# A change to a kernel

A Trainium2 kernel in raw Bass. Each change is traced through the code before it is run; then its result is given, and at the end why.

## The inputs

From the reference program:

~~~python
kernel_name = 'mk_xattn_ffn_d4_seqx_r8_13dc83'
~~~

The reference program's inputs, by name, type and shape:

~~~text
x: float32 [16, 64, 128]
ctx_1024: float32 [16, 64, 128]
mask_BxSxS2_ik0: int32 [16, 64, 64]
L0_ffn_ln_scale: float32 [128]
L0_ffn_ln_bias: float32 [128]
L0_ffn_attn_w: float32 [128, 128]
L0_ffn_attn_b: float32 [128]
L0_ffn_gate_w: float32 [8, 128]
L0_ffn_w1: float32 [8, 128, 512]
L0_ffn_b1: float32 [8, 512]
L0_ffn_w2: float32 [8, 512, 128]
L0_ffn_b2: float32 [8, 128]
L0_ffn_next_w: float32 [128, 128]
L0_ffn_next_b: float32 [128]
L1_xattn_Wq: float32 [128, 128]
L1_xattn_bq: float32 [128]
L1_xattn_Wk: float32 [128, 128]
L1_xattn_bk: float32 [128]
L1_xattn_Wv: float32 [128, 128]
L1_xattn_bv: float32 [128]
L1_xattn_Wo: float32 [128, 128]
L1_xattn_bo: float32 [128]
L1_ffn_w_gate: float32 [16, 128]
L1_ffn_w1_e: float32 [16, 64, 128]
L1_ffn_w3_e: float32 [16, 64, 128]
L1_ffn_w2_e: float32 [16, 128, 64]
L1_ffn_w1_s: float32 [128, 128]
L1_ffn_w3_s: float32 [128, 128]
L1_ffn_w2_s: float32 [128, 128]
L2_ffn_Wq: float32 [16, 128, 64]
L2_ffn_Wk: float32 [16, 128, 64]
L2_ffn_Wv: float32 [16, 8, 128, 64]
L2_ffn_Wo: float32 [16, 8, 64, 128]
L2_ffn_Wsel_v: float32 [16, 8, 128]
L2_ffn_Wsel_o: float32 [16, 8, 128]
L2_ffn_ln1_g: float32 [128]
L2_ffn_ln1_b: float32 [128]
L2_ffn_ln2_g: float32 [128]
L2_ffn_ln2_b: float32 [128]
L2_ffn_W1: float32 [128, 512]
L2_ffn_b1: float32 [512]
L2_ffn_W2: float32 [512, 128]
L2_ffn_b2: float32 [128]
L3_xattn_W_kv: float32 [128, 256]
L3_xattn_b_kv: float32 [256]
L3_xattn_W_q: float32 [128, 128]
L3_xattn_b_q: float32 [128]
L3_xattn_W_o: float32 [128, 128]
L3_xattn_b_o: float32 [128]
L3_ffn_Wg: float32 [128, 16]
L3_ffn_bg: float32 [16]
L3_ffn_w1: float32 [16, 128, 128]
L3_ffn_b1: float32 [16, 1]
L3_ffn_w2: float32 [16, 128, 128]
L3_ffn_b2: float32 [16, 1]
L3_ffn_w3: float32 [16, 128, 128]
L3_ffn_b3: float32 [16, 1]
~~~

## The kernel

This version passes the check below. Parts that the changes do not touch are left out, as marked.

~~~python
from contextlib import ExitStack
import concourse.bass as bass
from concourse import mybir
F32 = mybir.dt.float32
BF16 = mybir.dt.bfloat16
F32R = mybir.dt.float32r
I32 = mybir.dt.int32
ALU = mybir.AluOpType
ACT = mybir.ActivationFunctionType
AX = mybir.AxisListType
P = 128
T = 8
S = 64
TOK = 1024
# ... lines 15 to 25 left out
WB = dict(wq1=128, wq1p=128, wk1=128, wk1p=128, wv1=128, wo1=128, wk3=128, wv3=128, wq3=128, wo3=128,
          w_gate=16, wsel=256, W1=512, W2=512, wg_pad=240)
# ... lines 28 to 48 left out
LN_ROWS = [0, 1, 0, 1, 0, 1, 0, 1, 1, 0, 1]
COLUMNS_OF = [0, 2, 3, 4, 5, 6, 7, 9, 10]
ACC_COUNT = {}
_n = 0
# ... lines 53 to 58 stand in the diff
        jobs.append((name, banks, reads))
    def attention(i):
        for t in range(T + 1):
            if t < T:
# ... lines 63 to 94 stand in the diff
            job(f"U.{c}", 2, 1)
        if c == L1_LAG:
# ... lines 97 to 108 stand in the diff
            job(f"{m}{n}.0", 2, 1)
    job("s.0", 2, 1)
# ... lines 111 to 128 left out
                job(f"gt2.{(hp + 1) // 2}", 1, 1)
            job(f"o.{hp + 1}")
# ... lines 131 to 146 stand in the diff
            job(f"h1.{e + 1}", 2, 1)
# ... lines 148 to 155 left out
def build(nc, io):
    with ExitStack() as ctx:
# ... lines 158 to 164 left out
        def sem(name):
            return ctx.enter_context(nc.semaphore(name))
        X = sb("X", [P, T, P])
        XN, XN_r = sb_twice("XN", [P, T, P], 2)
        XT, XT_r = sb_twice("XT", [P, TOK], 2)
        ctxT = sb("ctxT_sb", [P, TOK])
# ... lines 171 to 173 left out
        KT = sb("KT", [P, TOK])
        QT = sb("QT", [P, TOK])
        PB = sb("PB", [P, 3, TOK])
# ... lines 177 to 199 left out
        (big,), (big_r,) = sb_twice("big", [P, 6, TOK])
        psum = ctx.enter_context(nc.psum_tensor("psum", [P, 4, 1024], F32))
        ACC = psum[:, 3, :]
        mx, rsum = mx2[:, 0, :], rsum2[:, 0, :]
        def col(name, i=0, n=1):
            at = COL_AT[name][0]
            return cols[:, at + i:at + i + n]
        def row(name):
            at, n = ROW_AT[name]
            return rows[:, at:at + n]
        def const(name):
            at, n = CONST_AT[name]
            return consts[:, at:at + n]
        def weight(name):
            at, n = WB_AT[name]
            return wb[:, at:at + n]
        def half(x, p):
            return x[:, 512 * p:512 * p + 512]
        def over(x, n, at=1):
            shape = list(x.shape)
            shape.insert(at, n)
            return x.unsqueeze(at).broadcast_to(shape)
        ident = const("ident")
        causal = bmask[:, 0:64]
# ... lines 224 to 227 left out
        attn_w = stage[:, 8192:8320]
        next_w = stage[:, 8320:8448]
        XAT = big[:, 5, :]
        SG = [QT[:, :], KT[:, :]]
        HID = [KX[i // 2][:, i % 2, :, :].rearrange("p h k -> p (h k)") for i in range(4)]
        X_hi, X_lo = PT_r[0][:, :], PT_r[1][:, :]
        w_l1_lo = stage_r[:, L1_AT:L1_AT + L1W].rearrange("p (m c n) -> p m c n", m=3, c=9)
        w_l1_hi = [big_r[:, 2 * m:2 * m + 2, :].rearrange("p a n -> p (a n)")[:, 0:9 * 128]
                   .rearrange("p (c n) -> p c n", c=9) for m in range(2)]
        w_l1 = stage[:, L1_AT:L1_AT + L1W].rearrange("p (m c n) -> p m c n", m=3, c=9)
        w_qkv = [stage[:, 1536 * i:1536 * (i + 1)] for i in range(2)]
        w_o = [stage[:, 3072 + 1024 * i:3072 + 1024 * (i + 1)] for i in range(2)]
        GVO = big[:, 0:2, :].rearrange("p a (t v g) -> p (a t) v g", t=4, v=2)
        YG = [big[:, 2, :], big[:, 3, :]]
        AT = [big[:, 4, :], big[:, 5, :]]
        ROTQ = XT[0][:, :]
        ROTK = ON[:, :, :].rearrange("p t n -> p (t n)")
        w_qkv_hi = [k[:, :, :, :].rearrange("p b h k -> p (b h k)")[:, 0:1536] for k in KX_r]
        w_qkv_lo = [stage_r[:, 1536 * i:1536 * (i + 1)] for i in range(2)]
        X2_hi = PT_r[1][:, :]
        X2_lo = ctxR_r[:, :, :].rearrange("p t n -> p (t n)")
# ... lines 249 to 251 left out
        w_l3_hi = [big_r[:, 2 * m:2 * m + 2, :].rearrange("p a (e n) -> p (a e) n", n=P) for m in range(2)]
# ... lines 253 to 279 left out
        dve_step = sem("dve_step")
# ... lines 281 to 283 left out
        xn_ready = [sem(f"xn_ready{p}") for p in range(2)]
        kx_ready = sem("kx_ready")
        vx_ready = sem("vx_ready")
        k_ready = sem("k_ready")
        q_ready = sem("q_ready")
        at_exp = sem("at_exp")
        at_out = sem("at_out")
# ... lines 291 to 293 left out
        gates_ready = sem("gates_ready")
# ... lines 295 to 302 stand in the diff
        v_ready = sem("v_ready")
# ... lines 304 to 318 left out
        def slot(name):
            return psum[:, slot_of[name], :]
        def take(pe, name):
            if read_before[name]:
                pe.wait_ge(slot_read[slot_of[name]], read_before[name])
            return slot(name)
        def full(name):
            return slot_full[slot_of[name]]
        def read(name):
            return slot_read[slot_of[name]]
        def wait_full(eng, name, banks=2):
            eng.wait_ge(slot_full[slot_of[name]], full_before[name] + banks)
        def wait_read(eng, name, reads=1):
            eng.wait_ge(slot_read[slot_of[name]], read_before[name] + reads)
# ... lines 333 to 360 left out
        def _(pool):
# ... lines 362 to 420 left out
            def rope2_sum(hp, m):
                wait_read(pool, f"{'qk'[m]}a.{hp}")
                wait_read(pool, f"{'qk'[m]}b.{hp}")
                dst, rot = (QT[:, :], ROTQ) if m == 0 else (KT[:, :], ROTK)
# ... lines 425 to 463 left out
        def _(act):
            act.dma_start(ctxT[:, :], io["ctxT"]).then_inc(ld_ctxT, 16)
# ... lines 466 to 470 left out
            act.dma_start(stage[:, 0:L0W], io["w_l0"]).then_inc(ld_l0, 16)
# ... lines 472 to 485 stand in the diff
                for t in range(T + 1):
                    if t == 3 and upper_parts:
                        act.wait_ge(ld_l1 if i == 1 else ld_l3, 16)
                    if upper_parts and 3 <= t < 3 + len(upper_parts):
                        upper(*upper_parts[t - 3])
                    if t < T:
                        wait_read(act, f"s{i}.{t}")
                        act.activation(PB[:, t % 3, :], PB[:, t % 3, :], ACT.Exp, scale=8.0 ** -0.5)\
                            .then_inc(at_exp, 1)
                    if t >= 1:
                        u = t - 1
                        if u >= 2:
                            act.wait_ge(acc_full, ACC_COUNT[f"att{i}"] + u - 1)
                        for p in range(2):
                            wait_full(act, f"p{i}.{u}", p + 1)
                            act.activation(half(PT[u % 2], p), half(slot(f"p{i}.{u}"), p), ACT.Copy)\
                                .then_inc(read(f"p{i}.{u}"), 1)
                    if i != 0 and t == 7:
                        out_columns(i, 0)
            def out_columns(i, p):
                wait_full(act, f"ot{i}.{p}", 1)
                act.activation(half(OC, p), slot(f"ot{i}.{p}")[:, 0:512], ACT.Copy).then_inc(read(f"ot{i}.{p}"), 1)
            def gate_columns(name, out):
                wait_full(act, name, 1)
                act.activation(out, slot(name)[0:96, 0:512].bitcast(BF16), ACT.Copy).then_inc(read(name), 1)
# ... lines 511 to 523 stand in the diff
                for c in range(4):
                    f = slice(128 * c, 128 * c + 128)
                    ins = act.activation(big[:, 2 + t % 2, f], slot(f"h.{t}")[:, f], ACT.Gelu,
                                         bias=col("b1_0", 4 * t + c))
                ins.then_inc(read(f"h.{t}"), 1)
# ... lines 529 to 533 left out
            columns(2)
            attention(1, [(w_l1_hi[m], w_l1[:, m]) for m in range(2)])
            out_columns(1, 1)
# ... lines 537 to 545 stand in the diff
            for c in range(9):
                if c >= 2:
                    wait_read(act, f"U.{c - 2}")
                for p in range(2):
                    wait_full(act, f"G.{c}", p + 1)
                    act.activation(half(SG[c % 2], p), half(slot(f"G.{c}"), p), ACT.Silu)\
                        .then_inc(read(f"G.{c}"), 1)
                if c == L1_LAG:
                    gate_columns("gt1", GT[:, :])
            columns(4)
            split_qkv(0)
            wait_read(act, "s2")
            act.activation(PB[:, 0, :], PB[:, 0, :], ACT.Exp, scale=128.0 ** -0.5).then_inc(at_exp, 1)
            split_qkv(1)
# ... lines 560 to 568 stand in the diff
            def numerators(hp):
                wait_read(act, f"s.{hp}")
                act.activation(PB[:, hp % 2, :], PB[:, hp % 2, :], ACT.Exp, scale=64.0 ** -0.5).then_inc(s_exp, 1)
            numerators(0)
            for hp in range(HP):
                for p in range(2):
                    wait_full(act, f"pt.{hp}", p + 1)
                    act.activation(half(PT[0], p), half(slot(f"pt.{hp}"), p), ACT.Copy).then_inc(read(f"pt.{hp}"), 1)
# ... lines 577 to 589 left out
            for p in range(2):
                wait_full(act, "k3", p + 1)
                act.activation(half(KT, p), half(slot("k3"), p), ACT.Identity, bias=col("bk3"))\
                    .then_inc(read("k3"), 1)
            columns(6, col("ln1_g"), col("ln1_b"))
            for c in range(4):
                wait_full(act, f"f.{c}")
                act.activation(big[:, c, :], slot(f"f.{c}"), ACT.Relu, bias=col("b1_2", c)).then_inc(read(f"f.{c}"), 1)
            columns(7)
            for p in range(2):
                wait_full(act, "q3", p + 1)
                act.activation(half(QT, p), half(slot("q3"), p), ACT.Identity, bias=col("bq3"))\
                    .then_inc(read("q3"), 1)
# ... lines 603 to 611 stand in the diff
                if m == 1 and e >= 2:
# ... lines 613 to 615 left out
                act.activation(A1[e % 2] if m == 1 else A2[e % 4], slot(name), ACT.Relu,
                               bias=row(f"b{m}_3")[:, e:e + 1]).then_inc(read(name), 1)
# ... lines 618 to 627 left out
        def _(dve):
# ... lines 629 to 633 left out
            def stats_of(l, src, p):
                q = slice(4 * p, 4 * p + 4)
                for t in range(4 * p, 4 * p + 4):
                    ins = dve.bn_stats(stats[:, t, :], src[:, t, :])
                settle(ins)
                for t in range(4 * p, 4 * p + 4):
                    ins = dve.bn_aggr(meanvar[:, t, :], stats[:, t, :])
                settle(ins)
                dve.tensor_scalar(vareps[:, q], meanvar[:, q, 1], EPS, None, ALU.add).then_inc(ln_var[p], 1)
            def scale(l, src, p):
# ... lines 644 to 667 left out
            def lower(dst, src, hi, n):
                dve.wait_ge(ff_hi, n)
                dve.tensor_tensor(dst, src, hi.bitcast(F32), ALU.subtract).then_inc(ff_lo, 1)
            def attention(i, after, lower_parts=()):
                for t in range(T + 2):
                    if lower_parts and 4 <= t < 4 + len(lower_parts):
                        lower(*lower_parts[t - 4])
                    if t < T:
                        name = f"s{i}.{t}"
                        wait_full(dve, name)
                        if t >= 3:
                            wait_full(dve, f"p{i}.{t - 3}")
                        sc = slot(name).rearrange("p (h k) -> p h k", h=H)
                        m = mx2[:, t % 2, :]
                        settle(dve.tensor_reduce(m, sc, AX.X, ALU.max))
                        dve.tensor_tensor(PB[:, t % 3, :].rearrange("p (h k) -> p h k", h=H), sc,
                                          over(m, S, 2), ALU.subtract).then_inc(read(name), 1)
                    if t >= 2:
                        u = t - 2
                        dve.wait_ge(acc_full, ACC_COUNT[f"att{i}"] + u + 1)
                        o = ACC[:, 512 * (u % 2):512 * (u % 2) + 144].rearrange("p (h d) -> p h d", h=H)
                        r = rsum2[:, u % 2, :]
                        settle(dve.reciprocal(r, o[:, :, 8]))
                        dve.tensor_tensor(ON[:, u, :].rearrange("p (h d) -> p h d", h=H), o[:, :, 0:8],
                                          over(r, 8, 2), ALU.mult).then_inc(at_out, 1)
                        if i == 0:
                            dve.wait_ge(at_out, u + 1)
                            ins = dve.tensor_tensor(X[:, u, :], X[:, u, :], ON[:, u, :], ALU.add)
                            if u in (3, 7):
# ... lines 697 to 704 stand in the diff
                        for j in range(2):
                            rows_j = slice(64 * j, 64 * j + 64)
                            dve.tensor_tensor(
                                VX[v][rows_j, 8 * n + 4 * m:8 * n + 4 * m + 4, :, j, 0:8],
# ... lines 709 to 733 stand in the diff
                    stats_of(l, X, 0)
                attention(i, {8: first}, lower_parts)
# ... lines 736 to 743 stand in the diff
                settle(dve.tensor_copy(dst(1), rest))
                settle(dve.tensor_tensor(rest, rest, dst(1), ALU.subtract))
                dve.tensor_copy(dst(2), rest).then_inc(gates_ready, 1)
            def ranks(v, n, lt, work, work2, out):
                a, b = over(v, n, 2), over(v, n, 3)
# ... lines 749 to 757 left out
            for j in range(2):
# ... lines 759 to 772 stand in the diff
            scale(2, XN[1], 1)
# ... lines 774 to 776 left out
            dve.tensor_scalar(maskB[:, :, :], maskI, 0.0, HIDDEN, ALU.is_equal, ALU.mult).then_inc(mask_ready, 1)
            def experts_out(p):
                dve.wait_ge(acc_full, ACC_COUNT["eo"] + 4 * p + 4)
                dve.tensor_tensor(half(OC, p).rearrange("p (t n) -> p t n", t=4),
                                  half(ACC, p).rearrange("p (t n) -> p t n", t=4),
                                  over(col("b2_0", 4 * p, 4), P, 2), ALU.add).then_inc(acc_read, 1)
            def add_next(p):
                wait_full(dve, f"nx.{p}", 1)
                dve.tensor_tensor(rows_of(ON, p), slot(f"nx.{p}")[:, 0:512].rearrange("p (t n) -> p t n", t=4),
                                  over(row("next_b"), 4), ALU.add).then_inc(read(f"nx.{p}"), 1)
                dve.wait_ge(nx_gelu, p + 1)
                settle(dve.tensor_tensor(rows_of(X, p), rows_of(X, p), rows_of(ON, p), ALU.add))
                stats_of(3, X, p)
            experts_out(0)
            add_next(0)
# ... lines 792 to 803 stand in the diff
            gsum = small[:, 192:224].rearrange("p (t g) -> p t g", t=T)
# ... lines 805 to 853 left out
            s2 = slot("s2").rearrange("p (t k) -> p t k", t=T)
            p2 = PB[:, 0, :].rearrange("p (t k) -> p t k", t=T)
            settle(dve.tensor_reduce(mx[:, 0:8], s2, AX.X, ALU.max))
            dve.tensor_tensor(p2, s2, over(mx[:, 0:8], P, 2), ALU.subtract).then_inc(read("s2"), 1)
# ... lines 858 to 860 left out
            for t in range(T):
                wait_full(dve, "o2", t // 4 + 1)
                ins = dve.scalar_tensor_tensor(out=X[:, t, :], in0=slot("o2")[:, 128 * t:128 * t + 128],
                                               scalar=rsum[:, t:t + 1], in1=X[:, t, :], op0=ALU.mult, op1=ALU.add)
                if t % 4 == 3:
                    ins.then_inc(read("o2"), 1)
                    wait_read(dve, "o2", t // 4 + 1)
                    stats_of(6, X, t // 4)
# ... lines 869 to 874 stand in the diff
                wait_full(dve, name)
                if hp >= 1:
                    dve.wait_ge(roped, 2 * hp)
                dst = ((QT[:, :], ROTQ), (KT[:, :], ROTK))[m][n]
                v = lambda x: x.rearrange("p (b k) -> p b k", k=S)
                dve.tensor_tensor(v(dst), v(slot(name)), over(const(("cos2", "sin2")[n]), 16), ALU.mult)\
                    .then_inc(read(name), 1)
# ... lines 882 to 885 left out
            def top2(hp, part):
                s2 = GVO[:, :, :, 16 * hp:16 * hp + 16].rearrange("p t v (j e) -> p (t v) j e", j=2)
                src, out = (s2, first) if part < 3 else (left, eq)
# ... lines 889 to 924 left out
            def gate_values(hp, t):
# ... lines 926 to 929 left out
                dve.tensor_tensor(YG[t % 2].rearrange("p (g v) -> p g v", v=64),
                                  slot(name).rearrange("p (g v) -> p g v", v=64),
                                  over(GVO[:, t, 0, 16 * hp:16 * hp + 16], 64, 2), ALU.mult)\
                    .then_inc(read(name), 1)
            def gate_outputs(hp, e):
# ... lines 935 to 938 left out
                    wait_read(dve, f"o.{hp}", 2)
# ... lines 940 to 947 stand in the diff
            wait_read(dve, "gs.1")
# ... lines 949 to 979 left out
            for p in range(2):
# ... lines 981 to 984 left out
                settle(dve.tensor_tensor(rows_of(X, p), rows_of(X, p), rows_of(XN[1], p), ALU.add))
                stats_of(9, X, p)
            for p in range(2):
# ... lines 988 to 995 stand in the diff
            rowgate = small[:, 256:384].rearrange("p (t e) -> p t e", t=T)
# ... lines 997 to 1003 stand in the diff
                if e >= 2:
                    wait_full(dve, f"h2.{e - 2}")
                settle(dve.tensor_copy(A1_hi[e % 2], A1[e % 2]))
                dve.tensor_tensor(A1_lo[e % 2], A1[e % 2], A1_hi[e % 2].bitcast(F32), ALU.subtract)\
                    .then_inc(a1_parts, 1)
            dve.tensor_scalar(logits, slot("lg")[:, 0:128], col("bg"), None, ALU.add).then_inc(read("lg"), 1)
            wait_read(dve, "lg")
            settle(dve.tensor_reduce(mx[:, 0:2], by_batch, AX.X, ALU.max))
            dve.tensor_tensor(by_batch, by_batch, over(mx[:, 0:2], S, 2), ALU.subtract).then_inc(l3_shift, 1)
# ... lines 1013 to 1039 left out
            for e in range(16):
# ... lines 1041 to 1046 left out
                dve.tensor_tensor(A3[e % 2], A2[e % 4], slot(f"E3.{e}"), ALU.mult)\
                    .then_inc(read(f"E3.{e}"), 1)
# ... lines 1049 to 1053 left out
            ins.then_inc(x_final, 1)
        @block.tensor
# ... lines 1056 to 1076 stand in the diff
                pe.matmul(out, w[0], x[1], start=False, stop=True, skip_group_check=True)
                return pe.matmul(out, w[0], x[0], start=False, stop=True, skip_group_check=True)
            def columns_of(parts, at, n):
                return [x[:, at:at + n] for x in parts]
            def project_parts(name, w, x):
# ... lines 1082 to 1089 stand in the diff
                    s = take(pe, name)
# ... lines 1091 to 1097 left out
            def attention(i, q, wait_q, mask, v):
                for t in range(T + 2):
# ... lines 1100 to 1124 left out
                    if t >= 2:
# ... lines 1126 to 1129 left out
                        if u >= 2:
                            pe.wait_ge(at_out, 8 * ATT[i] + u - 1)
                        for hp in range(HP):
                            for bb in range(2):
                                at = 512 * (u % 2) + 18 * hp
                                ins = pe.matmul(ACC[64 * bb:64 * bb + 64, at:at + 18],
# ... lines 1136 to 1146 stand in the diff
                        project_outputs(i, 0)
            def turned_outputs(i, p):
                name = f"ot{i}.{p}"
                s = take(pe, name)
                pe.wait_ge(at_out, 8 * ATT[i] + 4 * p + 4)
# ... lines 1152 to 1175 left out
            def accumulate(x, w, first, last):
                for t in range(T):
                    ins = pe.matmul(ACC[:, 128 * t:128 * t + 128], x[:, 128 * t:128 * t + 128], w,
                                    start=first and t % 4 == 0, stop=True, skip_group_check=True)
                    if last and t == 3:
# ... lines 1181 to 1205 stand in the diff
                    done(ins, name)
                if t >= 1:
                    u = t - 1
                    wait_read(pe, f"h.{u}")
                    for c in range(4):
                        ins = pe.matmul(ACC[:, 128 * u:128 * u + 128], w2_0[:, u, c, :],
                                        big[:, 2 + u % 2, 128 * c:128 * c + 128], start=c == 0, stop=c == 3)
                    ins.then_inc(acc_full, 1)
                if t in (6, 8):
                    p = (t - 6) // 2
# ... lines 1216 to 1234 stand in the diff
                    for m in range(2):
                        project_parts(f"{'GU'[m]}.{c}", (w_l1_hi[m][:, c, :], w_l1_lo[:, m, c, :]), (X_hi, X_lo))
# ... lines 1237 to 1242 left out
                u = c - L1_LAG - 1
# ... lines 1244 to 1253 stand in the diff
                    ins = pe.matmul(s[:, c], XT[0][:, c], ctxT[:, c], start=False, stop=True,
                                    skip_group_check=True)
                done(ins, "s2")
            s = take(pe, "p2")
# ... lines 1258 to 1265 left out
            for t in range(T):
                if t % 4 == 0:
                    wait_read(pe, "p2", t // 4 + 1)
                c = slice(128 * t, 128 * t + 128)
# ... lines 1270 to 1279 stand in the diff
                                    start=True, stop=True)
                    if t % 2 == 1:
                        done(ins, f"gs.{g}")
# ... lines 1283 to 1329 left out
            def project_out(hp, e):
# ... lines 1331 to 1337 stand in the diff
            scores2(0)
# ... lines 1339 to 1343 left out
            for hp in range(HP):
# ... lines 1345 to 1363 left out
                if hp < HP - 1:
                    if hp % 2 == 1:
                        output_gates((hp + 1) // 2)
# ... lines 1367 to 1375 stand in the diff
                for c in range(4):
                    ins = pe.matmul(ACC[:, 128 * t:128 * t + 128], big[:, c, 128 * t:128 * t + 128],
# ... lines 1378 to 1397 stand in the diff
                if e < 15:
                    project_parts(f"h1.{e + 1}", w3(0, e + 1), (X_hi, X_lo))
# ... lines 1400 to 1415 left out
def kernel(**inputs):
# ... lines 1417 to 1437 left out
    arrays["cols"] = pack(COLS, dict(
        ln_scale=column("L0_ffn_ln_scale"), ln_bias=column("L0_ffn_ln_bias"), attn_b=column("L0_ffn_attn_b"),
        b1_0=a["L0_ffn_b1"].reshape(8, 4, P).transpose(2, 0, 1).reshape(P, 32),
        b2_0=a["L0_ffn_b2"].T,
        bq1=column("L1_xattn_bq"), bq1p=column("L1_xattn_bq")[partner1],
        bk1=column("L1_xattn_bk"), bk1p=column("L1_xattn_bk")[partner1],
# ... lines 1444 to 1451 left out
    wg_pad = np.zeros((P, 240), f32)
    wg_pad[:, 112:128] = a["L3_ffn_Wg"]
    wsel = np.stack([a["L2_ffn_Wsel_v"], a["L2_ffn_Wsel_o"]]).transpose(3, 0, 1, 2).reshape(P, 256)
    arrays["wb"] = pack(WB, dict(
        wq1=a["L1_xattn_Wq"].T, wq1p=a["L1_xattn_Wq"][partner1].T,
        wk1=a["L1_xattn_Wk"].T, wk1p=a["L1_xattn_Wk"][partner1].T,
        wv1=a["L1_xattn_Wv"].T, wo1=a["L1_xattn_Wo"].T,
        wk3=W_kv[:, :, 0].reshape(P, P), wv3=W_kv[:, :, 1].reshape(P, P),
        wq3=a["L3_xattn_W_q"], wo3=a["L3_xattn_W_o"], w_gate=a["L1_ffn_w_gate"].T, wsel=wsel,
        W1=a["L2_ffn_W1"], W2=a["L2_ffn_W2"].reshape(4, P, P).transpose(1, 0, 2).reshape(P, 512),
        wg_pad=wg_pad))
# ... lines 1463 to 1485 left out
    turned = (d % 64 < 32)[:, None]
    sign2 = np.where(d % 32 < 16, -1, 1)[:, None]
    lower = lambda n: np.tile(np.tri(n, n, -1).reshape(1, n * n), (P, 1))
    arrays["consts"] = pack(CONSTS, dict(
        ident=np.eye(P), cos1=np.cos(ang1), sin1=np.sin(ang1) * sign1,
# ... lines 1491 to 1500 left out
        for half in range(2):
# ... lines 1502 to 1519 left out
~~~

## The check

Each version is built for the chip and then run in the instruction-level simulator with its race detector on. The run must end, and the outputs must be finite and agree with the reference within bounds. A version can fail by a data race, a semaphore race, a deadlock, NaN or inf, wrong values, a read of memory that it has not written, or a refusal by the build. The simulator fills memory that was never written with NaN and refuses most reads of bytes that still belong to an earlier tile.

## Change 1, to the kernel above

~~~diff
--- before.py
+++ after.py
@@ -53,6 +53,10 @@
 for _name, _k in (("att0", T), ("eo", T), ("att1", T), ("l1", 10), ("l2", 65), ("ff", 2), ("att3", T), ("l3", 17)):
     ACC_COUNT[_name] = _n
     _n += _k
+FF_PARTS, _n = {}, 0
+for _name, _k in (("w1", 2), ("x1", 2), ("x2", 2), ("w3", 4), ("x3", 2), ("end", 0)):
+    FF_PARTS[_name] = _n
+    _n += _k
 def psum_plan():
     jobs = []
     def job(name, banks=2, reads=2):
@@ -63,32 +67,37 @@
                 job(f"s{i}.{t}", 2, 1)
             if t >= 1:
                 job(f"p{i}.{t - 1}")
-            if i == 0 and t == 4:
-                job("k1a")
-                job("k1b")
+            if i == 0 and t in (3, 4):
+                job(f"k1{'ab'[t - 3]}")
             if i != 0 and t == 7:
                 job(f"ot{i}.0", 1, 1)
             if i != 0 and t == 8:
                 job(f"out{i}.0", 1, 1)
-    job("x.0")
+    def columns(n, p):
+        job(f"x.{n}.{p}", 1, 1)
+    columns(0, 0)
+    columns(0, 1)
     attention(0)
-    job("x.1")
-    job("xa")
     for t in range(T):
+        if t % 4 == 0:
+            columns(1, t // 4)
+            job(f"xa.{t // 4}", 1, 1)
         job(f"h.{t}", 1, 1)
         if t == 6:
             job("nx.0", 1, 1)
     job("nx.1", 1, 1)
     job("v1.0", 2, 4)
     job("v1.1", 2, 4)
-    job("x.2")
+    columns(2, 0)
     job("qa")
     job("qb")
+    columns(2, 1)
     attention(1)
     job("ot1.1", 1, 1)
     job("out1.1", 1, 1)
-    job("x.3")
+    columns(3, 0)
     job("rt", 1, 1)
+    columns(3, 1)
     for c in range(9 + L1_LAG):
         if c < 9:
             job(f"G.{c}")
@@ -97,12 +106,14 @@
             job("gt1", 1, 1)
         if L1_LAG <= c < 8 + L1_LAG:
             job(f"E1.{c - L1_LAG}", 2, 1)
-    job("x.4")
+    columns(4, 0)
     job("s2", 2, 1)
+    columns(4, 1)
     job("p2")
     job("o2")
-    job("x.5")
+    columns(5, 0)
     job("gs.0", 2, 1)
+    columns(5, 1)
     job("gs.1", 2, 1)
     for m in "qk":
         for n in "ab":
@@ -131,16 +142,20 @@
     job("k3")
     job("v3.0", 2, 4)
     job("v3.1", 2, 4)
-    job("x.6")
+    columns(6, 0)
     for c in range(4):
         job(f"f.{c}", 2, 1)
-    job("x.7")
+        if c == 1:
+            columns(6, 1)
+    columns(7, 0)
     job("q3")
+    columns(7, 1)
     attention(3)
     job("ot3.1", 1, 1)
     job("out3.1", 1, 1)
-    job("x.8")
+    columns(8, 0)
     job("lg", 1, 1)
+    columns(8, 1)
     job("h1.0", 2, 1)
     for e in range(16 + L3_LAG):
         if e < 15:
@@ -295,8 +310,6 @@
         ff_hi = sem("ff_hi")
         ff_lo = sem("ff_lo")
         a1_parts = sem("a1_parts")
-        x2_hi = sem("x2_hi")
-        x2_lo = sem("x2_lo")
         qkv_hi = sem("qkv_hi")
         qkv_lo = sem("qkv_lo")
         roped = sem("roped")
@@ -472,14 +485,18 @@
             for bb in range(2):
                 act.dma_start(ctxR[64 * bb:64 * bb + 64, :, :],
                               io["ctx"][8 * bb:8 * bb + 8].rearrange("t s d -> s t d")).then_inc(ld_ctxR, 16)
-            def columns(n, scale=None, bias=None):
+            def columns(n, scale=None, bias=None, hi=None):
                 for p in range(2):
-                    wait_full(act, f"x.{n}", p + 1)
-                    out, src = half(XT[n % 2], p), half(slot(f"x.{n}"), p)
+                    name = f"x.{n}.{p}"
+                    wait_full(act, name, 1)
+                    out, src = half(XT[n % 2], p), slot(name)[:, 0:512]
                     if scale is None:
-                        act.activation(out, src, ACT.Copy).then_inc(read(f"x.{n}"), 1)
+                        act.activation(out, src, ACT.Copy).then_inc(read(name), 1)
                     else:
-                        act.activation(out, src, ACT.Identity, scale=scale, bias=bias).then_inc(read(f"x.{n}"), 1)
+                        act.activation(out, src, ACT.Identity, scale=scale, bias=bias).then_inc(read(name), 1)
+                    if hi is not None:
+                        wait_read(act, name)
+                        upper(half(hi, p), out)
             def upper(dst, src):
                 act.activation(dst, src, ACT.Copy).then_inc(ff_hi, 1)
             def attention(i, upper_parts=()):
@@ -511,13 +528,15 @@
             columns(0)
             attention(0)
             act.wait_ge(ld_small, 48)
-            columns(1, col("ln_scale"), col("ln_bias"))
-            for p in range(2):
-                wait_full(act, "xa", p + 1)
-                act.activation(half(XAT, p), half(slot("xa"), p), ACT.Identity, bias=col("attn_b"))\
-                    .then_inc(read("xa"), 1)
-            act.wait_ge(vx_ready, 1)
             for t in range(T):
+                if t % 4 == 0:
+                    p = t // 4
+                    wait_full(act, f"x.1.{p}", 1)
+                    act.activation(half(XT[1], p), slot(f"x.1.{p}")[:, 0:512], ACT.Identity, scale=col("ln_scale"),
+                                   bias=col("ln_bias")).then_inc(read(f"x.1.{p}"), 1)
+                    wait_full(act, f"xa.{p}", 1)
+                    act.activation(half(XAT, p), slot(f"xa.{p}")[:, 0:512], ACT.Identity, bias=col("attn_b"))\
+                        .then_inc(read(f"xa.{p}"), 1)
                 wait_full(act, f"h.{t}", 1)
                 if t >= 2:
                     act.wait_ge(acc_full, ACC_COUNT["eo"] + t - 1)
@@ -537,9 +556,7 @@
             def split_qkv(hp):
                 act.wait_ge(ld_qkv[hp % 2], 16 * (hp // 2 + 1))
                 act.activation(w_qkv_hi[hp % 2], w_qkv[hp % 2], ACT.Copy).then_inc(qkv_hi, 1)
-            columns(3)
-            wait_read(act, "x.3", 2)
-            upper(X_hi, XT[1][:, :])
+            columns(3, hi=X_hi)
             wait_full(act, "rt", 1)
             act.activation(SC[:, :, :], slot("rt")[:, 0:128].rearrange("p (t e) -> p t e", t=T),
                            ACT.Sigmoid).then_inc(read("rt"), 1)
@@ -560,9 +577,7 @@
             for p in range(2):
                 wait_full(act, "p2", p + 1)
                 act.activation(half(PT[0], p), half(slot("p2"), p), ACT.Copy).then_inc(read("p2"), 1)
-            columns(5)
-            wait_read(act, "x.5", 2)
-            act.activation(X2_hi, XT[1][:, :], ACT.Copy).then_inc(x2_hi, 1)
+            columns(5, hi=X2_hi)
             for g in range(2):
                 wait_full(act, f"gs.{g}")
                 act.activation(big[:, g, :], slot(f"gs.{g}"), ACT.Sigmoid).then_inc(read(f"gs.{g}"), 1)
@@ -603,9 +618,7 @@
             attention(3, [(w_l3_hi[m][:, 8 * n:8 * n + 8, :], w_l3[:, m, 8 * n:8 * n + 8, :])
                           for m in range(2) for n in range(2)])
             out_columns(3, 1)
-            columns(8)
-            wait_read(act, "x.8", 2)
-            upper(X_hi, XT[0][:, :])
+            columns(8, hi=X_hi)
             def relu(m, e):
                 name = f"h{m}.{e}"
                 wait_full(act, name)
@@ -697,8 +710,8 @@
                                 settle(ins)
                     if t in after:
                         after[t]()
-            def values(i, bias, v):
-                for n in range(2):
+            def values(i, bias, v, parts=(0, 1)):
+                for n in parts:
                     name = f"v{i}.{n}"
                     for m in range(2):
                         wait_full(dve, name, m + 1)
@@ -709,25 +722,27 @@
                                 half(slot(name), m)[rows_j].rearrange("p (b h j d) -> p b h j d", b=4, h=HP, j=2)[:, :, :, j, :],
                                 over(bias[rows_j].rearrange("p (h j d) -> p h j d", h=HP, j=2)[:, :, j, :], 4),
                                 ALU.add).then_inc(read(name), 1)
-            def rope1(a, b, bias_a, bias_b, out, turned, done):
-                for p in range(2):
-                    wait_full(dve, a, p + 1)
-                    v = lambda x: half(x, p).rearrange("p (b k) -> p b k", k=S)
-                    dve.scalar_tensor_tensor(out=v(out), in0=v(slot(a)), scalar=bias_a, in1=over(const("cos1"), 8),
-                                             op0=ALU.add, op1=ALU.mult).then_inc(read(a), 1)
-                    wait_full(dve, b, p + 1)
-                    dve.scalar_tensor_tensor(out=v(turned), in0=v(slot(b)), scalar=bias_b,
-                                             in1=over(const("sin1"), 8), op0=ALU.add, op1=ALU.mult)\
-                        .then_inc(read(b), 1)
-                    wait_read(dve, b, p + 1)
-                    dve.tensor_tensor(half(out, p), half(out, p), half(turned, p), ALU.add).then_inc(done, 1)
+            def rope1_cos(name, bias, out, p):
+                v = lambda x: half(x, p).rearrange("p (b k) -> p b k", k=S)
+                wait_full(dve, name, p + 1)
+                dve.scalar_tensor_tensor(out=v(out), in0=v(slot(name)), scalar=bias, in1=over(const("cos1"), 8),
+                                         op0=ALU.add, op1=ALU.mult).then_inc(read(name), 1)
+            def rope1_sin(name, bias, out, turned, p, done):
+                v = lambda x: half(x, p).rearrange("p (b k) -> p b k", k=S)
+                wait_full(dve, name, p + 1)
+                dve.scalar_tensor_tensor(out=v(turned), in0=v(slot(name)), scalar=bias, in1=over(const("sin1"), 8),
+                                         op0=ALU.add, op1=ALU.mult).then_inc(read(name), 1)
+                wait_read(dve, name, p + 1)
+                dve.tensor_tensor(half(out, p), half(out, p), half(turned, p), ALU.add).then_inc(done, 1)
             def add_out(i, p):
                 name = f"out{i}.{p}"
                 wait_full(dve, name, 1)
                 dve.tensor_tensor(rows_of(X, p), rows_of(X, p), slot(name)[:, 0:512].rearrange("p (t n) -> p t n", t=4),
                                   ALU.add).then_inc(read(name), 1)
                 wait_read(dve, name)
-            def attention_and_norm(i, biased, l, lower_parts=()):
+            def lower_x(name, dst, src, hi, p):
+                lower(half(dst, p), half(src, p), half(hi, p), FF_PARTS[name] + p + 1)
+            def attention_and_norm(i, biased, l, lower_parts, lower_columns):
                 def first():
                     dve.wait_ge(x_added, biased)
                     add_out(i, 0)
@@ -736,8 +751,10 @@
                 scale(l, X, 0)
                 add_out(i, 1)
                 stats_of(l, X, 1)
+                lower_columns(0)
                 scale(l, X, 1)
                 scaled(l)
+                lower_columns(1)
             def three_parts(gates, dst, n, rest):
                 settle(dve.tensor_copy(dst(0), gates))
                 settle(dve.tensor_tensor(rest, gates, dst(0), ALU.subtract))
@@ -759,14 +776,19 @@
                 r = slice(64 * j, 64 * j + 64)
                 ins = dve.tensor_copy(VX[0][r, :, :, j, 0:8], ctxV[r])
             ins.then_inc(vx_ready, 1)
-            def keys1():
+            def keys1_cos():
                 dve.wait_ge(ld_small, 48)
-                rope1("k1a", "k1b", col("bk1"), col("bk1p"), KT, big[:, 2, :], k_ready)
+                for p in range(2):
+                    rope1_cos("k1a", col("bk1"), KT, p)
+            def keys1_sin():
+                for p in range(2):
+                    wait_read(dve, "k1a", p + 1)
+                    rope1_sin("k1b", col("bk1p"), KT, big[:, 2, :], p, k_ready)
             def second_norm(p):
                 scale(1, X, p)
                 scaled(1, [p])
                 stats_of(2, XN[1], p)
-            attention(0, {4: keys1, 5: lambda: stats_of(1, X, 0), 6: lambda: second_norm(0),
+            attention(0, {3: keys1_cos, 4: keys1_sin, 5: lambda: stats_of(1, X, 0), 6: lambda: second_norm(0),
                           7: lambda: scale(2, XN[1], 0)})
             stats_of(1, X, 1)
             second_norm(1)
@@ -792,12 +814,16 @@
             experts_out(1)
             scale(3, X, 0)
             add_next(1)
+            values(1, row("bv1"), 1, [0])
             scale(3, X, 1)
+            values(1, row("bv1"), 1, [1])
             scaled(3)
-            values(1, row("bv1"), 1)
-            rope1("qa", "qb", col("bq1"), col("bq1p"), QT, PB[:, 0, :], q_ready)
-            attention_and_norm(1, 1, 4, [(w_l1_lo[:, m], w_l1[:, m], w_l1_hi[m], m + 1) for m in range(2)])
-            lower(X_lo, XT[1][:, :], X_hi, 3)
+            for p in range(2):
+                rope1_cos("qa", col("bq1"), QT, p)
+                wait_read(dve, "qa", p + 1)
+                rope1_sin("qb", col("bq1p"), QT, PB[:, 0, :], p, q_ready)
+            attention_and_norm(1, 1, 4, [(w_l1_lo[:, m], w_l1[:, m], w_l1_hi[m], FF_PARTS["w1"] + m + 1)
+                                         for m in range(2)], lambda p: lower_x("x1", X_lo, XT[1], X_hi, p))
             wait_read(dve, "rt")
             s4 = SC[:, :, :].rearrange("p t (g e) -> p (t g) e", g=4)
             pairs = small[:, 0:192].rearrange("p (g n) -> p g n", n=6)
@@ -869,6 +895,8 @@
             for p in range(2):
                 scale(6, X, p)
             scaled(6)
+            for p in range(2):
+                lower_x("x2", X2_lo, XT[1], X2_hi, p)
             def rope2_product(hp, k):
                 m, n = k // 2, k % 2
                 name = f"{'qk'[m]}{'ab'[n]}.{hp}"
@@ -940,8 +968,6 @@
                 if n >= 2:
                     dve.wait_ge(acc_full, ACC_COUNT["l2"] + n - 1)
                 dve.tensor_tensor(AT[e % 2], OC[:, :], slot(name), ALU.mult).then_inc(read(name), 1)
-            dve.wait_ge(x2_hi, 1)
-            dve.tensor_tensor(X2_lo, XT[1][:, :], X2_hi.bitcast(F32), ALU.subtract).then_inc(x2_lo, 1)
             for k in range(4):
                 rope2_product(0, k)
             wait_read(dve, "gs.0")
@@ -988,8 +1014,9 @@
                 scale(9, X, p)
             scaled(9)
             attention_and_norm(3, 3, 10, [(w_l3_lo[:, m, 8 * n:8 * n + 8, :], w_l3[:, m, 8 * n:8 * n + 8, :],
-                                           w_l3_hi[m][:, 8 * n:8 * n + 8, :], 4 + 2 * m + n)
-                                          for m in range(2) for n in range(2)])
+                                           w_l3_hi[m][:, 8 * n:8 * n + 8, :], FF_PARTS["w3"] + 2 * m + n + 1)
+                                          for m in range(2) for n in range(2)],
+                               lambda p: lower_x("x3", X_lo, XT[0], X_hi, p))
             logits = small[:, 0:128]
             by_batch = logits.rearrange("p (b k) -> p b k", b=2)
             work = small[:, 128:256]
@@ -997,7 +1024,6 @@
             best8 = small[:, 384:400]
             outbias = small[:, 400:408]
             rest = small[:, 512:640].rearrange("p (t e) -> p t e", t=T)
-            lower(X_lo, XT[0][:, :], X_hi, 8)
             wait_full(dve, "lg", 1)
             def first_parts(e):
                 wait_read(dve, f"h1.{e}")
@@ -1056,21 +1082,17 @@
         def _(pe):
             def done(ins, name):
                 ins.then_inc(full(name), 1)
-            def rows_to_columns(n, src=None):
+            def rows_to_columns(n, p):
                 l = COLUMNS_OF[n]
-                name = f"x.{n}"
+                name = f"x.{n}.{p}"
                 s = take(pe, name)
-                for t in range(T):
-                    if t % 4 == 0:
-                        pe.wait_ge(xn_ready[t // 4], l + 1)
-                    ins = pe.transpose(s[:, 128 * t:128 * t + 128], XN[LN_ROWS[l]][:, t, :], ident)
-                    if t % 4 == 3:
-                        done(ins, name)
-            def project(name, w, x, wait=None):
-                s = take(pe, name)
-                for p in range(2):
-                    if wait is not None:
-                        wait(p)
+                pe.wait_ge(xn_ready[p], l + 1)
+                for t in range(4):
+                    ins = pe.transpose(s[:, 128 * t:128 * t + 128], XN[LN_ROWS[l]][:, 4 * p + t, :], ident)
+                done(ins, name)
+            def project(name, w, x, halves=(0, 1)):
+                s = take(pe, name) if 0 in halves else slot(name)
+                for p in halves:
                     done(pe.matmul(half(s, p), w, half(x, p), start=True, stop=True), name)
             def in_parts(out, w, x):
                 pe.matmul(out, w[1], x[0], start=True, stop=True, skip_group_check=True)
@@ -1082,8 +1104,8 @@
                 s = take(pe, name)
                 for p in range(2):
                     done(in_parts(half(s, p), w, columns_of(x, 512 * p, 512)), name)
-            def columns_there(n):
-                return lambda p: wait_read(pe, f"x.{n}", p + 1)
+            def columns_there(n, p=1):
+                wait_read(pe, f"x.{n}.{p}")
             def project_values(i, w):
                 for n in range(2):
                     name = f"v{i}.{n}"
@@ -1136,11 +1158,10 @@
                                                 PT[u % 2][:, 128 * hp + 64 * bb:128 * hp + 64 * bb + 64],
                                                 VX[v[0]][:, 2 * u + bb, hp, :, :], start=True, stop=True)
                         ins.then_inc(acc_full, 1)
-                    if i == 0 and t == 4:
+                    if i == 0 and t in (3, 4):
                         pe.wait_ge(ld_wb, 16)
                         pe.wait_ge(ld_ctxT, 16)
-                        project("k1a", weight("wk1"), ctxT)
-                        project("k1b", weight("wk1p"), ctxT)
+                        project(f"k1{'ab'[t - 3]}", weight(("wk1", "wk1p")[t - 3]), ctxT)
                     if i != 0 and t == 7:
                         turned_outputs(i, 0)
                     if i != 0 and t == 8:
@@ -1181,25 +1202,28 @@
                         ins.then_inc(acc_full, 1)
                 ins.then_inc(acc_full, 1)
             pe.wait_ge(ld_small, 48)
-            rows_to_columns(0)
-            attention(0, XT[0], lambda p: wait_read(pe, "x.0", p + 1), lambda t: causal,
+            for p in range(2):
+                rows_to_columns(0, p)
+            attention(0, XT[0], lambda p: columns_there(0, p), lambda t: causal,
                       (0, lambda: pe.wait_ge(vx_ready, 1)))
-            rows_to_columns(1)
             pe.wait_ge(ld_l0, 16)
-            s = take(pe, "xa")
-            for p in range(2):
-                wait_read(pe, "x.1", p + 1)
+            def enter_ff0(p):
+                rows_to_columns(1, p)
+                s = take(pe, f"xa.{p}")
+                columns_there(1, p)
+                pe.matmul(s[:, 0:512], attn_w, half(XT[1], p), start=True, stop=True, skip_group_check=True)
                 pe.wait_ge(xn_ready[p], 2)
-                pe.matmul(half(s, p), attn_w, half(XT[1], p), start=True, stop=True, skip_group_check=True)
-                for t in range(4 * p, 4 * p + 4):
-                    ins = pe.matmul(s[:, 128 * t:128 * t + 128], XN[1][:, t, :], ident,
+                for t in range(4):
+                    ins = pe.matmul(s[:, 128 * t:128 * t + 128], XN[1][:, 4 * p + t, :], ident,
                                     start=False, stop=True, skip_group_check=True)
-                done(ins, "xa")
+                done(ins, f"xa.{p}")
             for t in range(T + 1):
+                if t in (0, 4):
+                    enter_ff0(t // 4)
                 if t < T:
                     name = f"h.{t}"
                     s = take(pe, name)
-                    wait_read(pe, "xa", t // 4 + 1)
+                    wait_read(pe, f"xa.{t // 4}")
                     for c in range(4):
                         ins = pe.matmul(s[:, 128 * c:128 * c + 128], w1_0[:, t, 128 * c:128 * c + 128],
                                         XAT[:, 128 * t:128 * t + 128], start=True, stop=True)
@@ -1216,19 +1240,22 @@
                     pe.wait_ge(acc_read, p + 1)
                     half_rows(f"nx.{p}", OC, next_w, p)
             project_values(1, weight("wv1"))
-            rows_to_columns(2)
-            project("qa", weight("wq1"), XT[0], columns_there(2))
-            project("qb", weight("wq1p"), XT[0])
+            for p in range(2):
+                rows_to_columns(2, p)
+                columns_there(2, p)
+                project("qa", weight("wq1"), XT[0], [p])
+                project("qb", weight("wq1p"), XT[0], [p])
             attention(1, QT, lambda p: pe.wait_ge(q_ready, p + 1), None, (1, lambda: wait_read(pe, "v1.1", 4)))
             attention_out(1)
-            rows_to_columns(3)
-            s = take(pe, "rt")
-            wait_read(pe, "x.3", 2)
-            for t in range(T):
-                ins = pe.matmul(s[:, 16 * t:16 * t + 16], XT[1][:, 128 * t:128 * t + 128], weight("w_gate"),
-                                start=True, stop=True)
+            for p in range(2):
+                rows_to_columns(3, p)
+                s = take(pe, "rt") if p == 0 else slot("rt")
+                columns_there(3, p)
+                for t in range(4 * p, 4 * p + 4):
+                    ins = pe.matmul(s[:, 16 * t:16 * t + 16], XT[1][:, 128 * t:128 * t + 128], weight("w_gate"),
+                                    start=True, stop=True)
             done(ins, "rt")
-            pe.wait_ge(ff_lo, 3)
+            pe.wait_ge(ff_lo, FF_PARTS["x2"])
             pe.wait_ge(ld_sel, 16)
             for c in range(9 + L1_LAG + 1):
                 if c < 9:
@@ -1244,10 +1271,10 @@
                 if u >= 0:
                     wait_read(pe, f"E1.{u}" if u < 8 else "U.8")
                     accumulate(HID[u % 4], w_l1[:, 2, u, :], u == 0, u == 8)
-            rows_to_columns(4)
-            s = take(pe, "s2")
-            for p in range(2):
-                wait_read(pe, "x.4", p + 1)
+            for p in range(2):
+                rows_to_columns(4, p)
+                s = take(pe, "s2") if p == 0 else slot("s2")
+                columns_there(4, p)
                 pe.matmul(half(s, p), identb, over(blocks, 4), start=True, stop=True, skip_group_check=True)
                 for t in range(4 * p, 4 * p + 4):
                     c = slice(128 * t, 128 * t + 128)
@@ -1270,10 +1297,10 @@
                 ins = pe.matmul(s[:, c], PT[0][:, c], ctxR[:, t, :], start=True, stop=True)
                 if t % 4 == 3:
                     done(ins, "o2")
-            rows_to_columns(5)
             for g in range(2):
+                rows_to_columns(5, g)
                 s = take(pe, f"gs.{g}")
-                wait_read(pe, "x.5", 2)
+                columns_there(5, g)
                 for t in range(4):
                     ins = pe.matmul(s[:, 256 * t:256 * t + 256],
                                     XT[1][:, 128 * (4 * g + t):128 * (4 * g + t) + 128], weight("wsel"),
@@ -1331,7 +1358,7 @@
                 wait_read(pe, f"E2.{hp}.{e}")
                 accumulate(AT[e % 2], w_o[hp % 2][:, 128 * e:128 * e + 128],
                            hp == 0 and e == 0, hp == HP - 1 and e == E0 - 1)
-            pe.wait_ge(x2_lo, 1)
+            pe.wait_ge(ff_lo, FF_PARTS["w3"])
             pe.wait_ge(qkv_lo, 1)
             for k in range(4):
                 rope2_job(0, k)
@@ -1367,9 +1394,14 @@
                     outputs2(hp + 1)
             project("k3", weight("wk3"), ctxT)
             project_values(3, weight("wv3"))
-            rows_to_columns(6)
-            for c in range(4):
-                project(f"f.{c}", weight("W1")[:, 128 * c:128 * c + 128], XT[0], columns_there(6))
+            W1 = [weight("W1")[:, 128 * c:128 * c + 128] for c in range(4)]
+            for p in range(2):
+                rows_to_columns(6, p)
+                columns_there(6, p)
+                for c in range(2):
+                    project(f"f.{c}", W1[c], XT[0], [p])
+            for c in range(2, 4):
+                project(f"f.{c}", W1[c], XT[0])
             for c in range(4):
                 wait_read(pe, f"f.{c}")
             for t in range(T):
@@ -1378,20 +1410,23 @@
                                     weight("W2")[:, 128 * c:128 * c + 128], start=c == 0, stop=c == 3)
                 if t % 4 == 3:
                     ins.then_inc(acc_full, 1)
-            rows_to_columns(7)
-            project("q3", weight("wq3"), XT[1], columns_there(7))
+            for p in range(2):
+                rows_to_columns(7, p)
+                columns_there(7, p)
+                project("q3", weight("wq3"), XT[1], [p])
             pe.wait_ge(mask_ready, 1)
             attention(3, QT, lambda p: wait_read(pe, "q3", p + 1), lambda t: maskB[:, t, :],
                       (0, lambda: wait_read(pe, "v3.1", 4)))
             attention_out(3)
-            rows_to_columns(8)
-            s = take(pe, "lg")
-            wait_read(pe, "x.8", 2)
-            for t in range(T):
-                ins = pe.matmul(s[:, 0:128], weight("wg_pad")[:, 112 - 16 * t:240 - 16 * t],
-                                XT[0][:, 128 * t:128 * t + 128], start=t == 0, stop=t == T - 1)
+            for p in range(2):
+                rows_to_columns(8, p)
+                s = take(pe, "lg") if p == 0 else slot("lg")
+                columns_there(8, p)
+                for t in range(4 * p, 4 * p + 4):
+                    ins = pe.matmul(s[:, 0:128], weight("wg_pad")[:, 112 - 16 * t:240 - 16 * t],
+                                    XT[0][:, 128 * t:128 * t + 128], start=t == 0, stop=t == T - 1)
             done(ins, "lg")
-            pe.wait_ge(ff_lo, 8)
+            pe.wait_ge(ff_lo, FF_PARTS["end"])
             w3 = lambda m, e: (w_l3_hi[m][:, e, :], w_l3_lo[:, m, e, :])
             project_parts("h1.0", w3(0, 0), (X_hi, X_lo))
             for e in range(16 + L3_LAG + 1):
~~~

### Trace

1. The hunks in order.
 - FF_PARTS is a new table: w1=0, x1=2, x2=4, w3=6, x3=10, end=12.
 - PSUM plan: each `x.n` and `xa` becomes two one-bank jobs; k1a moves to t=3 and k1b stays at t=4.
 - Semaphores `x2_hi` and `x2_lo` go.
 - ACT: `columns` takes `hi`. The layer 0 FF entry (XT[1], XAT) goes inside the h loop, and `act.wait_ge(vx_ready, 1)` goes.
 - DVE: `values` takes `parts`, rope1 splits in two, and `lower_x` writes X_lo/X2_lo by halves, X2_lo earlier than before.
 - PE: `rows_to_columns(n, p)`, `project` by halves, `enter_ff0(p)` at t=0 and t=4; rt, s2, gs, f, q3 and lg by halves; new ff_lo thresholds.

2. Do the ff counts agree? ACT issues `upper` as 2 (w1), 2 (x1), 2 (x2), 4 (w3), 2 (x3). DVE waits 1,2 / 3,4 / 5,6 / 7..10 / 11,12 in the same order, since `lower_x` waits `FF_PARTS[name] + p + 1`. PE waits 4, 6, 12. Each equals the sum of the stages before it, so the table is consistent.

3. k1a at t=3. Plan: s0.3, p0.2, k1a, s0.4, p0.3, k1b. PE projects k1a after its t=3 accumulation, and DVE reads it in `after[3]`. `keys1_sin` waits `wait_read(dve, "k1a", p + 1)` before the add into KT. k1b needs slot reads that DVE has already made. No wait points backwards.

4. Query halves. Plan: nx.1, v1.0, v1.1, x.2.0, qa, qb, x.2.1. With three slots in rotation, qa needs v1.0's four reads and qb needs v1.1's. DVE issues both `values` parts before rope1, and neither waits on qa. x.2.1 needs only ACT's read of x.2.0. This does not stall.

5. Could `lower_columns(0)` before `scale(l, X, 1)` hang? It waits for ACT's first `upper`, which needs x.3.0, which needs xn_ready[0] from `scale(l, X, 0)`, already issued. ACT then waits for x.3.1 only after that increment. X_hi is PT[0] and X_lo is PT[1]; PE finished reading both in attention before transposing x.3.0. The same holds for x.8.

6. X2_lo earlier: it lies over ctxR, which PE reads for o2. DVE waited for both o2 halves before LN 6, so those reads are over. `f` by halves: x.6.1 reuses x.6.0's slot, f.2 reuses f.0's, after ACT's reads. The lg group stays open across the x.8.1 transposes, but those write another slot, and the Trainium skill's PSUM page limits `first_mm` clearing to its own bank and quadrants.

7. The removed `act.wait_ge(vx_ready, 1)`: the wait is also passed to PE's attention(0) as `(0, lambda: pe.wait_ge(vx_ready, 1))`. ACT's gelu waits for `h.t`, which PE produces after that attention. That path replaces the wait.

8. The layer 0 FF entry: what does PE now know before it writes ACC? Formerly both halves of x.1 came before h.0. COLUMNS_OF[1] = 2, so `rows_to_columns(1)` waited xn_ready[0] and xn_ready[1] for 3, and l=2 for p=1 is `scale(2, XN[1], 1)`, which DVE issues after its whole attention(0). Now `enter_ff0(0)` waits only `pe.wait_ge(xn_ready[0], 3)`; the later wait for 2 is weaker.

9. When can xn_ready[0] reach 3? The schedule is `7: lambda: scale(2, XN[1], 0)`, run from `after[7]` at the end of DVE's t=7 trip. In that trip u = t-2 = 5. The trips t=8 (u=6) and t=9 (u=7) come later on DVE. u=6 reads `ACC[:, 0:144]` (512*(6%2)=0, bank 0) through the reciprocal and the multiply, then increments at_out to 7.

10. What does PE write next into that bank? In the FF loop at t=1, u=0: `pe.matmul(ACC[:, 128 * u:128 * u + 128], ...)` writes columns 0..127, and u=1 writes 128..255. Both overlap 0..143. Is there a wait in front? The printed loop has only `wait_read(pe, f"h.{u}")`. In attention, PE's last wait is for u=7: `at_out, 8 * ATT[i] + u - 1`, six reads, covering u up to 5. The u=6 read is the seventh.

11. Does another chain carry the u=6 read? h.0 needs ACT's xa.0, which needs x.1.0. ACT's own attention waits on s0.t reads (last at DVE t=7) and acc_full, which PE raises. The slots before x.1.0, xa.0 and h.0 are s0.7, p0.6 and p0.7; their reads belong to DVE t=7 and to ACT. at_out is waited on by PE only for u>=2, and `turned_outputs` runs only for i != 0. Gelu's acc_full wait at t>=2 is PE's count again. No printed chain includes DVE's t=8 trip. The first wait that does is xn_ready[1] in `enter_ff0(1)` at t=4, after u=0..2 have been written.

12. The u=7 read lies in bank 1 (512..655). PE reaches it with u=4 at t=5, after `enter_ff0(1)`, so that half is ordered. Only bank 0 is exposed. In time DVE probably reads early, as PE must first go through x.1.0, xa.0, h.0 and gelu, so values would likely be right; the order is still unsupported. The Trainium skill's PSUM page says TensorE writing and VectorE reading one bank and quadrant need a semaphore.

13. Forecast: counts, slots and halves hold elsewhere. Splitting the FF entry drops the dependency on the second half's normalisation, which had covered DVE's last attention reads of ACC. The u=6 read of ACC bank 0 and the expert matmul for u=0 are left unordered on every schedule, so the race detector is expected to report a data race there first.

Verdict before the run: it fails with a data race (chance of passing: 9 in 100).

### Result

The version failed with a data race.

~~~text
PsumBankConflict: PSUM bank conflict (core 0): PE WRITE(psum) and the earlier DVE READ(psum) both use PSUM bank 6, partitions 0-31, and nothing orders them: the earlier instruction is DVE instruction #96 and engine PE is only synchronized with DVE instructions through #94.
Prior Instruction I-1420 : DVE TensorTensor wait:S[dve_step]>=24 out=[dt.float32@ON0_set+768:[[1024, 128], [1, 128]]] in=[dt.float32@psum_set+3072:[[4096, 128], [9, 16], [1, 8]], dt.float32@rsum_set:[[32, 128], [1, 16], [0, 8]]] op=AluOpType.mult  update:S[at_out]++1
Current Instruction I-3554 :  PE Matmult wait:S[slot_read1]>=11 out=[dt.float32@psum_set+3072:[[4096, 128], [1, 128]]] in=[dt.float32@big0_set+2048:[[6144, 128], [1, 128]], dt.float32@stage0_set+4096:[[8576, 128], [1, 128]]] start_tensor_calc=True stop_tensor_calc=False tile_size=(128, 128) tile_position=(0, 0) 
~~~

## Trying a fix

Steps 9 to 11 found it. PSUM bank 6 is ACC's first bank; DVE #96 (I-1420) is the u=6 multiply, whose update makes at_out 7. PE's I-3554, the u=0 expert matmul, knows DVE only through #94. PE must wait for at_out 7 before that first write.

~~~diff
--- before.py
+++ after.py
@@ -1232,4 +1232,6 @@
                     u = t - 1
                     wait_read(pe, f"h.{u}")
+                    if u == 0:
+                        pe.wait_ge(at_out, 7)
                     for c in range(4):
                         ins = pe.matmul(ACC[:, 128 * u:128 * u + 128], w2_0[:, u, c, :],
~~~

The seventh at_out increment completes the u=6 read, so every expert write to bank 0 follows it; xn_ready[1] in enter_ff0(1) still covers bank 1 before u=4. DVE's u=6 trip needs only matmuls that PE has already issued, so no cycle arises. The eighth increment follows DVE's own wait for seven, so the count is safe. The remaining risk is a fault in another halved stage that this race hid. Chance of passing: 85 in 100.

The patched version passed the check.

The run confirms the wait for 7: `at_out` orders the u=6 read before the first bank 0 write, with no deadlock. The simulator shows this; the patched version was not run on a chip. It is a cure without surplus order and gives up only the unsafe start before that read. The same wait before `enter_ff0(0)` would also order that read, but would hold PE back before work that does not touch the bank; it was not run. The split hunks were run only together.

## Why change 1 failed

The rule is in both the message and the Trainium skill's PSUM page: PE writes and DVE reads of one bank and quadrant must be ordered. Before the change, `rows_to_columns(1)` waited for both xn_ready semaphores to reach 3. The second follows DVE's whole attention(0), so every ACC read was covered.

The page says the hardware does not arbitrate, so a chip can raise `PSUM_COLLISION` and return wrong data if they overlap. How often they would is not run.

The trace in hindsight. The forecast was right, by the right cause. Steps 8 to 11 decided it.

Step 4's "x.2.1 needs only ACT's read of x.2.0" holds for the slot alone. `rows_to_columns(2, 1)` also waits for xn_ready[1] ≥ 4 (COLUMNS_OF[2] = 3), which `scale(3, X, 1)` likely supplies, as its body is left out; the step's verdict stands. Step 6 is loose in "DVE waited for both o2 halves before LN 6": `stats_of(6, X, 0)` comes before the wait for the second half, but `lower_x` comes after both waits, so its conclusion stands.

Slot rotation in steps 3, 4, 6 and 11, and the place where the vx_ready callback runs in step 7, rest on left-out lines. The patched version keeps those parts and differs by one wait, so the simulator accepts them. Step 12's likely-right values are not run.

To carry over. When a two-half wait is split so that work on the first half starts early, list what the second half's semaphore also ordered, such as the last VectorE reads of a PSUM accumulator bank that TensorE writes next.
